# Software-pipelining the GNN phase: reordered adjacency cast, transposes, projections and layernorm across ScalarE, TensorE and VectorE

A Trainium2 kernel in raw Bass, reviewed for correctness before it was run.

## The reference

~~~python
import numpy as np
import jax
import jax.numpy as jnp
def _softmax(x, axis=-1):
    return jax.nn.softmax(x, axis=axis)
def _gelu(x):
    return jax.nn.gelu(x, approximate=True)
def _silu(x):
    return jax.nn.silu(x)
def _sigmoid(x):
    return jax.nn.sigmoid(x)
def _layernorm(x, axis=-1, eps=1e-05):
    m = jnp.mean(x, axis=axis, keepdims=True)
    v = jnp.var(x, axis=axis, keepdims=True)
    return (x - m) / jnp.sqrt(v + eps)
def _scatter_add(tgt, idx, src, axis=0):
    return tgt.at[idx].add(src)
def _segment_sum(src, seg, n):
    return jax.ops.segment_sum(src, seg, n)
kernel_name = 'mk_adj_ffn_d1_adj_r2_ae7d67'
def setup_inputs(seed: int=0):
    np.random.seed(seed)
    _w = jnp.asarray
    def _rec_inputs():
        import jax
        import jax.numpy as jnp
        _gk = jax.random.key(seed)
        x = -0.0002928 + 1 * jax.random.normal(jax.random.fold_in(_gk, 1), (16, 512, 128), jnp.float32)
        _a = jax.random.bernoulli(jax.random.fold_in(_gk, 2), 0.00390625, (16, 512, 512))
        _a = jnp.logical_or(_a, jnp.swapaxes(_a, -1, -2))
        _a = jnp.logical_or(_a, jnp.eye(512, dtype=bool))
        adj = _a.astype(jnp.int32)
        return (x, adj)
    x, adj = _rec_inputs()
    def _L0_gnn_setup():
        import jax, jax.numpy as jnp
        import numpy as np
        key = jax.random.key(seed)
        k1, k2, k3, k4 = jax.random.split(key, 4)
        B, N, F, U = (8, 1024, 128, 128)
        x = jax.random.normal(k1, (B, N, F), dtype=jnp.float32)
        adj = jax.random.randint(k2, (B, N, N), 0, 2, dtype=jnp.int32)
        W_msg = jax.random.normal(k3, (F, U), dtype=jnp.float32) / np.sqrt(F)
        W_upd = jax.random.normal(k4, (F, U), dtype=jnp.float32) / np.sqrt(F)
        bias = jnp.zeros((U,), dtype=jnp.float32)
        return {'x': x, 'adj': adj, 'W_msg': W_msg, 'W_upd': W_upd, 'bias': bias}
    _L0_gnn_all = _L0_gnn_setup()
    _L0_gnn_in = {k: v for k, v in _L0_gnn_all.items() if k in ('W_msg', 'W_upd', 'bias')}
    del _L0_gnn_all
    def _L0_ffn_setup():
        import jax, jax.numpy as jnp
        import numpy as np
        TOP_K = 2
        LN_EPS = 1e-05
        key = jax.random.key(seed)
        ks = jax.random.split(key, 8)
        B, S, D, E, H = (16, 512, 128, 8, 512)
        x = jax.random.normal(ks[0], (B, S, D), dtype=jnp.float32)
        Wr = jax.random.normal(ks[1], (D, E), dtype=jnp.float32) * 0.1
        br = jnp.zeros((E,), dtype=jnp.float32)
        ln_g = jnp.ones((E, D), dtype=jnp.float32)
        ln_b = jnp.zeros((E, D), dtype=jnp.float32)
        W1 = jax.random.normal(ks[2], (E, D, H), dtype=jnp.float32) * (1.0 / np.sqrt(D))
        b1 = jnp.zeros((E, H), dtype=jnp.float32)
        W2 = jax.random.normal(ks[3], (E, H, D), dtype=jnp.float32) * (1.0 / np.sqrt(H))
        b2 = jnp.zeros((E, D), dtype=jnp.float32)
        return {'x': x, 'Wr': Wr, 'br': br, 'ln_g': ln_g, 'ln_b': ln_b, 'W1': W1, 'b1': b1, 'W2': W2, 'b2': b2}
    _L0_ffn_all = _L0_ffn_setup()
    _L0_ffn_in = {k: v for k, v in _L0_ffn_all.items() if k in ('Wr', 'br', 'ln_g', 'ln_b', 'W1', 'b1', 'W2', 'b2')}
    del _L0_ffn_all
    return {'x': x, 'adj': adj, 'L0_gnn_W_msg': _L0_gnn_in['W_msg'], 'L0_gnn_W_upd': _L0_gnn_in['W_upd'], 'L0_gnn_bias': _L0_gnn_in['bias'], 'L0_ffn_Wr': _L0_ffn_in['Wr'], 'L0_ffn_br': _L0_ffn_in['br'], 'L0_ffn_ln_g': _L0_ffn_in['ln_g'], 'L0_ffn_ln_b': _L0_ffn_in['ln_b'], 'L0_ffn_W1': _L0_ffn_in['W1'], 'L0_ffn_b1': _L0_ffn_in['b1'], 'L0_ffn_W2': _L0_ffn_in['W2'], 'L0_ffn_b2': _L0_ffn_in['b2']}
def reference(x, adj, L0_gnn_W_msg, L0_gnn_W_upd, L0_gnn_bias, L0_ffn_Wr, L0_ffn_br, L0_ffn_ln_g, L0_ffn_ln_b, L0_ffn_W1, L0_ffn_b1, L0_ffn_W2, L0_ffn_b2):
    import jax
    import jax.numpy as jnp
    def _L0_gnn_ref(x, adj, W_msg, W_upd, bias):
        import jax, jax.numpy as jnp
        import numpy as np
        a = adj.astype(x.dtype)
        h = jnp.einsum('bnf,fu->bnu', x, W_msg)
        msg_sum = jnp.einsum('bij,biu->bju', a, h)
        deg = jnp.sum(a, axis=1)
        messages = jnp.where(deg[..., None] > 0, msg_sum / jnp.maximum(deg, 1.0)[..., None], 0.0)
        out = jnp.einsum('bnf,fu->bnu', x, W_upd) + messages + bias
        return jax.nn.relu(out)
    def _L0_ffn_ref(x, Wr, br, ln_g, ln_b, W1, b1, W2, b2):
        import jax, jax.numpy as jnp
        import numpy as np
        TOP_K = 2
        LN_EPS = 1e-05
        B, S, D = x.shape
        N = B * S
        xt = x.reshape(N, D)
        logits = xt @ Wr + br
        probs = jax.nn.softmax(logits, axis=-1)
        top_p, top_idx = jax.lax.top_k(probs, TOP_K)
        weights = top_p / top_p.sum(axis=-1, keepdims=True)
        mu = xt.mean(axis=-1, keepdims=True)
        var = ((xt - mu) ** 2).mean(axis=-1, keepdims=True)
        xn = (xt - mu) * jax.lax.rsqrt(var + LN_EPS)
        xe = xn[None, :, :] * ln_g[:, None, :] + ln_b[:, None, :]
        h = jax.nn.gelu(jnp.einsum('end,edh->enh', xe, W1) + b1[:, None, :], approximate=False)
        y = jnp.einsum('enh,ehd->end', h, W2) + b2[:, None, :]
        y_tok = jnp.transpose(y, (1, 0, 2))
        sel = jnp.take_along_axis(y_tok, top_idx[:, :, None], axis=1)
        out = (weights[:, :, None] * sel).sum(axis=1)
        return out.reshape(B, S, D)
    x = x + _L0_gnn_ref(_layernorm(x, axis=-1), adj, L0_gnn_W_msg, L0_gnn_W_upd, L0_gnn_bias)
    x = x + _L0_ffn_ref(_layernorm(x, axis=-1), L0_ffn_Wr, L0_ffn_br, L0_ffn_ln_g, L0_ffn_ln_b, L0_ffn_W1, L0_ffn_b1, L0_ffn_W2, L0_ffn_b2)
    return x
_drawn_inputs = setup_inputs
def setup_inputs(seed=0):
    import zlib
    import numpy as np
    out = dict(_drawn_inputs(seed))
    spreads = {'L0_gnn_bias': (0.0, 0.1),
     'L0_ffn_br': (0.0, 0.1),
     'L0_ffn_ln_g': (1.0, 0.2),
     'L0_ffn_ln_b': (0.0, 0.1),
     'L0_ffn_b1': (0.0, 0.1),
     'L0_ffn_b2': (0.0, 0.1)}
    factors = {}
    for name, (base, spread) in spreads.items():
        noise = np.random.default_rng([zlib.crc32(name.encode()), seed]).standard_normal(out[name].shape)
        drawn = base * np.exp(spread * noise) if base else spread * noise
        out[name] = jnp.asarray(drawn.astype(out[name].dtype))
    for name, factor in factors.items():
        out[name] = (out[name] * factor).astype(out[name].dtype)
    return out
~~~

## The kernel before

This version passed the check below.

~~~python
from contextlib import ExitStack
import concourse.bass as bass
from concourse import mybir
ALU = mybir.AluOpType
ACT = mybir.ActivationFunctionType
AX_X = mybir.AxisListType.X
F32 = mybir.dt.float32
F16 = mybir.dt.float16
I32 = mybir.dt.int32
U32 = mybir.dt.uint32
P = 128
GROUPS = (6, 6, 4)
TILE = 256
EPS = 1e-5
BIG = 3e38
RSQRT_SEED = 1597463007.0
def kernel_body(nc, x, adj, W_msg, W_upd, bias, Wr, br, ln_g, ln_b, W1, b1, W2, b2, out):
    B, S, D = x.shape
    E, _, H = W1.shape
    TB = S // P
    HB = H // P
    Q = TILE // P
    assert D == P and sum(GROUPS) == B and all(n % 2 == 0 and n > 2 for n in GROUPS)
    G = len(GROUPS)
    B0 = [sum(GROUPS[:g]) for g in range(G)]
    NTOK = [n * TB for n in GROUPS]
    NTILE = [2 * n * S // TILE + E - 1 for n in GROUPS]
    K0 = [sum(NTILE[:g]) for g in range(G)]
    NMAX = max(NTOK)
    SHIFT = TILE.bit_length() - 1
    ctx = ExitStack()
    with ctx:
        def sb(name, shape, dt):
            return ctx.enter_context(nc.sbuf_tensor(name, shape, dt))
        def psum(name, shape):
            return ctx.enter_context(nc.psum_tensor(name, shape, F32))
        def sem(name):
            return ctx.enter_context(nc.semaphore(name))
        rows_d = [nc.dram_tensor(f"rows_{g}", (NTILE[g] * TILE, 2 * D), F16, kind="Internal").ap() for g in range(G)]
        outs_d = [nc.dram_tensor(f"outs_{g}", (NTILE[g] * TILE, D), F32, kind="Internal").ap() for g in range(G)]
        ident = sb("ident", [P, P], F32)
        ident16 = sb("ident16", [P, P], F16)
        before = sb("before", [P, P], F16)
        ones16 = sb("ones16", [P, P], F16)
        ones = sb("ones", [P, NMAX * E], F32)
        desc = sb("desc", [P, E], F32)
        tile_no = sb("tile_no", [P, max(NTILE)], F32)
        wgnn = sb("wgnn", [P, 2 * D], F32)
        bias_bc = sb("bias_bc", [P, D], F32)
        wr = sb("wr", [P, E], F32)
        br_bc = sb("br_bc", [P, E], F32)
        b2_bc = sb("b2_bc", [P, E * D], F32)
        vecs = sb("vecs", [2 * E + E * HB, D], F32)
        vecsT = sb("vecsT", [P, 2 * E + E * HB], F32)
        b1p = sb("b1p", [P, E * HB], F32)
        w1s = sb("w1s", [P, 2, E * H], F16)
        w2s = sb("w2s", [P, 2, E * H], F16)
        stage1 = sb("stage1", [P, 2, H], F32)
        stage2 = sb("stage2", [P, 2, H], F32)
        zero = sb("zero", [P, 2048], F16)
        xs = sb("xs", [P, B * TB, D], F32)
        shared = sb("shared", [P, 2 * 2 * NMAX * D], F32)
        used = [0]
        def carve(words):
            used[0] += words
            assert used[0] <= 2 * 2 * NMAX * D
            return shared[:, used[0] - words:used[0]]
        adj_raw = carve(2 * TB * S).bitcast(I32).rearrange("p (a t j) -> p a t j", a=2, t=TB)
        a16 = carve(TB * S).bitcast(F16).rearrange("p (a t j) -> p a t j", a=2, t=TB)
        xn = carve(2 * TB * D).rearrange("p (a t f) -> p a t f", a=2, t=TB)
        xnT = carve(2 * TB * P).rearrange("p (a n) -> p a n", a=2)
        haug = carve(TB * (2 * D + 2)).bitcast(F16).rearrange("p (a t f) -> p a t f", a=2, t=TB)
        upd = carve(2 * TB * D).rearrange("p (a t f) -> p a t f", a=2, t=TB)
        gsum = carve(TB * D).rearrange("p (t f) -> p t f", t=TB)
        yg = shared[:].rearrange("p (a c t f) -> p a c t f", a=2, c=2, f=D)
        dmax = sb("dmax", [P, TB], F32)
        drec = sb("drec", [P, TB], F32)
        rdeg = sb("rdeg", [P, TB], F32)
        st = sb("st", [P, NMAX, 6], F32)
        mean = sb("mean", [P, NMAX], F32)
        var = sb("var", [P, NMAX], F32)
        rstd = sb("rstd", [P, NMAX], F32)
        rstd2 = sb("rstd2", [P, NMAX], F32)
        sA = sb("sA", [P, NMAX], F32)
        sB = sb("sB", [P, NMAX], F32)
        sI = sb("sI", [P, NMAX], I32)
        xh = sb("xh", [P, 2, NMAX, 2 * D], F16)
        lg = sb("lg", [P, NMAX, E], F32)
        cand = sb("cand", [P, NMAX, E], F32)
        pick1 = sb("pick1", [P, NMAX, E], F32)
        pick2 = sb("pick2", [P, NMAX, E], F32)
        top1 = sb("top1", [P, NMAX], F32)
        top2 = sb("top2", [P, NMAX], F32)
        key = sb("key", [P, NMAX], F32)
        mask = sb("mask", [P, E, NMAX], F16)
        run = sb("run", [P, E * NMAX], F32)
        pos = sb("pos", [P, E, NMAX], F32)
        cnt = sb("cnt", [P, E], F32)
        tiles_i = sb("tiles_i", [P, E], I32)
        tiles = sb("tiles", [P, E], F32)
        tend = sb("tend", [P, E], F32)
        off = sb("off", [P, E], F32)
        cmpt = sb("cmpt", [1, max(NTILE), E], F32)
        tile_exp = sb("tile_exp", [1, sum(NTILE)], I32)
        slot = sb("slot", [P, 2, B * TB], U32)
        ediff = sb("ediff", [P, NMAX], F32)
        eexp = sb("eexp", [P, NMAX], F32)
        eden = sb("eden", [P, NMAX], F32)
        wt = sb("wt", [P, 2, B * TB], F32)
        xrow = sb("xrow", [P, 2, Q * 2 * D], F16)
        xsT = sb("xsT", [P, 2, 2 * TILE], F16)
        act = sb("act", [P, 2, HB, TILE], F32)
        ht = sb("ht", [P, 2, 2, HB, TILE], F16)
        yrow = sb("yrow", [P, 2, Q, D], F32)
        ps_a = psum("ps_a", [P, HB, TILE])
        ps_b = psum("ps_b", [P, HB, TILE])
        ps_h = [ps_a, ps_b]
        ps_t = psum("ps_t", [P, 512])
        ps_y = [psum(f"ps_y{i}", [P, 512]) for i in range(2)]
        ps_w = psum("ps_w", [P, 512])
        ps_lg = ps_y[0]
        ps_t16 = ps_t[:, 0:TILE].bitcast(F16)
        const_dma = sem("const_dma")
        vecs_dma = sem("vecs_dma")
        x_loaded = [sem(f"x_loaded{g}") for g in range(G)]
        adj_loaded = [sem(f"adj_loaded{i}") for i in range(2)]
        w1_loaded = [sem(f"w1_loaded{i}") for i in range(2)]
        w2_loaded = [sem(f"w2_loaded{i}") for i in range(2)]
        zeroed = sem("zeroed")
        consts_made = sem("consts_made")
        zero_made = sem("zero_made")
        chain = sem("chain")
        adj_cast = sem("adj_cast")
        ln_ready = sem("ln_ready")
        turned = sem("turned")
        turn_copied = sem("turn_copied")
        hu_done = sem("hu_done")
        h_hi_ready = sem("h_hi_ready")
        h_ready = sem("h_ready")
        msg_done = sem("msg_done")
        deg_step = sem("deg_step")
        msg_scaled = sem("msg_scaled")
        x1_ready = sem("x1_ready")
        logits_done = sem("logits_done")
        row_hi_ready = sem("row_hi_ready")
        row_lo_ready = sem("row_lo_ready")
        mask_ready = sem("mask_ready")
        ranks_done = sem("ranks_done")
        diff_ready = sem("diff_ready")
        exp_ready = sem("exp_ready")
        routed = sem("routed")
        scattered = [sem(f"scattered{g}") for g in range(G)]
        vecs_turned = sem("vecs_turned")
        vecs_ready = sem("vecs_ready")
        w1_hi = sem("w1_hi")
        w2_hi = sem("w2_hi")
        w1_lo = sem("w1_lo")
        w2_lo = sem("w2_lo")
        b1_done = sem("b1_done")
        weights_ready = sem("weights_ready")
        rows_loaded = [sem(f"rows_loaded{i}") for i in range(2)]
        rows_turned = sem("rows_turned")
        rows_ready = sem("rows_ready")
        hid_done = sem("hid_done")
        act_ready = sem("act_ready")
        act_hi_ready = sem("act_hi_ready")
        act_lo_ready = sem("act_lo_ready")
        y_done = sem("y_done")
        y_copied = sem("y_copied")
        y_stored = [sem(f"y_stored{i}") for i in range(2)]
        gathered = [sem(f"gathered{g}") for g in range(G)]
        half_mixed = sem("half_mixed")
        mixed = sem("mixed")
        out_stored = sem("out_stored")
        PE, DVE, ACTE = mybir.EngineType.PE, mybir.EngineType.DVE, mybir.EngineType.Activation
        def batches(eng, g, step):
            b0, n = B0[g], GROUPS[g]
            step(b0, 0)
            with eng.Fori(0, (n - 2) // 2) as u:
                for p in range(2):
                    step(b0 + 1 + p + 2 * u, (1 + p) % 2)
            step(b0 + n - 1, 1)
        def ffn_tiles(eng, g, head, step):
            k0, n = K0[g], NTILE[g]
            for j in range(head):
                step(k0 + j, (k0 + j) % 2, (k0 + j) // 2)
            pairs = (n - head) // 2
            with eng.Fori(0, pairs) as u:
                for p in range(2):
                    c = k0 + head + p
                    step(c + 2 * u, c % 2, c // 2 + u)
            for j in range(head + 2 * pairs, n):
                step(k0 + j, (k0 + j) % 2, (k0 + j) // 2)
        def ffn_tiles_last_alone(eng, g, step):
            k0, n = K0[g], NTILE[g]
            head = 4 if g == 0 else 2
            head += (n - 1 - head) % 2
            for j in range(head):
                step(k0 + j, (k0 + j) % 2, (k0 + j) // 2)
            with eng.Fori(0, (n - 1 - head) // 2) as u:
                for p in range(2):
                    c = k0 + head + p
                    step(c + 2 * u, c % 2, c // 2 + u)
            step(k0 + n - 1, (k0 + n - 1) % 2, (k0 + n - 1) // 2)
        def expert_of(k, engine):
            return nc.values_load(tile_exp[0:1, bass.ds(k, 1)], engines=[engine], min_val=0, max_val=E - 1,
                                  skip_runtime_bounds_check_because="a sum of E - 1 comparisons")
        x_v = x.rearrange("b (p t) f -> p b t f", t=TB)
        out_v = out.rearrange("b (p t) f -> p b t f", t=TB)
        adj_v = adj.rearrange("b (p t) j -> p b (t j)", t=TB)
        rows_v = [r.rearrange("(j p q) c -> p j (q c)", p=P, q=Q) for r in rows_d]
        outs_v = [o.rearrange("(j p q) c -> p j (q c)", p=P, q=Q) for o in outs_d]
        block = ctx.enter_context(nc.Block())
        @block.sync
        def _(sp):
            sp.dma_start(xs[:, 0:NTOK[0], :].rearrange("p (b t) f -> p b t f", t=TB),
                         x_v[:, 0:GROUPS[0]]).then_inc(x_loaded[0], 16)
            sp.dma_start(adj_raw[:, 0].rearrange("p t j -> p (t j)"), adj_v[:, 0, :]).then_inc(adj_loaded[0], 16)
            for dst, src in ((wgnn[:, 0:D], W_msg), (wgnn[:, D:2 * D], W_upd), (wr[:], Wr),
                             (bias_bc[:], bias.rearrange("(a n) -> a n", a=1).to_broadcast((P, D))),
                             (br_bc[:], br.rearrange("(a n) -> a n", a=1).to_broadcast((P, E))),
                             (b2_bc[:], b2.rearrange("(a e) n -> a (e n)", a=1).to_broadcast((P, E * D)))):
                sp.dma_start(dst, src).then_inc(const_dma, 16)
            sp.dma_start(adj_raw[:, 1].rearrange("p t j -> p (t j)"), adj_v[:, 1, :]).then_inc(adj_loaded[1], 16)
            for dst, src in ((vecs[0:E, :], ln_g), (vecs[E:2 * E, :], ln_b),
                             (vecs[2 * E:, :], b1.rearrange("e (c p) -> (e c) p", p=P))):
                sp.dma_start(dst, src).then_inc(vecs_dma, 16)
            def load_adj(b, par):
                sp.wait_ge(adj_cast, b - 1)
                sp.dma_start(adj_raw[:, par:par + 1].rearrange("p a t j -> p a (t j)"),
                             adj_v[:, bass.ds(b, 1), :]).then_inc(adj_loaded[par], 16)
            def clear_rows(g):
                n = NTILE[g] * TILE * 2 * D
                cols = n // P
                flat = rows_d[g].rearrange("(p r) c -> p (r c)", p=P)
                at = 0
                while at < cols:
                    w = min(2048, cols - at)
                    sp.dma_start(flat[:, at:at + w], zero[:, 0:w]).then_inc(zeroed, 16)
                    at += w
            with sp.Fori(0, (GROUPS[0] - 2) // 2) as u:
                for p in range(2):
                    load_adj(2 + p + 2 * u, p)
            sp.wait_ge(zero_made, 1)
            clear_rows(0)
            for g in range(1, G):
                sp.dma_start(xs[:, TB * B0[g]:TB * B0[g] + NTOK[g], :].rearrange("p (b t) f -> p b t f", t=TB),
                             x_v[:, B0[g]:B0[g] + GROUPS[g]]).then_inc(x_loaded[g], 16)
            for p in range(2):
                load_adj(B0[1] + p, p)
            for e in range(E):
                if e >= 2:
                    sp.wait_ge(w1_lo, e - 1)
                    sp.wait_ge(w2_lo, e - 1)
                    sp.wait_ge(b1_done, e - 1)
                sp.dma_start(stage1[:, e % 2, :], W1[e]).then_inc(w1_loaded[e % 2], 16)
                sp.dma_start(stage2[:, e % 2, :].rearrange("p (c d) -> p c d", d=D),
                             W2[e].rearrange("(c p) d -> p c d", p=P)).then_inc(w2_loaded[e % 2], 16)
            for g in range(1, G):
                clear_rows(g)
            with sp.Fori(0, (B - B0[1] - 2) // 2) as u:
                for p in range(2):
                    load_adj(B0[1] + 2 + p + 2 * u, p)
            def load_rows(g, k, par):
                sp.dma_start(xrow[:, par:par + 1, :], rows_v[g][:, bass.ds(k - K0[g], 1), :])\
                    .then_inc(rows_loaded[par], 16)
            def store_y(g, k, par):
                sp.wait_ge(y_copied, k + 1)
                sp.dma_start(outs_v[g][:, bass.ds(k - K0[g], 1), :],
                             yrow[:, par:par + 1].rearrange("p a q d -> p a (q d)")).then_inc(y_stored[par], 16)
            def store_out(g):
                for b in range(B0[g], B0[g] + GROUPS[g]):
                    sp.wait_ge(mixed, b + 1)
                    sp.dma_start(out_v[:, b], xs[:, b * TB:(b + 1) * TB, :]).then_inc(out_stored, 16)
            LAG = 4
            for g in range(G):
                sp.wait_ge(scattered[g], 16 * 2 * NTOK[g])
                def step(k, par, half):
                    if not (isinstance(k, int) and k < 2):
                        sp.wait_ge(rows_turned, k - 1)
                    load_rows(g, k, par)
                    if not (isinstance(k, int) and k - K0[g] < LAG):
                        store_y(g, k - LAG, par)
                ffn_tiles(sp, g, LAG + 1, step)
                for k in range(K0[g] + NTILE[g] - LAG, K0[g] + NTILE[g]):
                    store_y(g, k, k % 2)
                if g >= 2:
                    store_out(g - 2)
            for g in range(G - 2, G):
                store_out(g)
            sp.wait_ge(out_stored, 16 * B)
        @block.gpsimd
        def _(pool):
            pool.memset(ident[:], 0.0).then_inc(consts_made, 1)
            pool.memset(ident16[:], 0.0).then_inc(consts_made, 1)
            pool.memset(before[:], 1.0).then_inc(consts_made, 1)
            pool.iota(desc[:], pattern=[[-1, E]], base=E, channel_multiplier=0,
                      allow_small_or_imprecise_dtypes=True).then_inc(consts_made, 1)
            pool.iota(tile_no[:], pattern=[[1, max(NTILE)]], base=0, channel_multiplier=0,
                      allow_small_or_imprecise_dtypes=True).then_inc(consts_made, 1)
            pool.wait_ge(consts_made, 5)
            for m in (ident, ident16):
                pool.affine_select(out=m[:], in_=m[:], compare_op=ALU.not_equal, fill=1.0, base=0,
                                   pattern=[[-1, P]], channel_multiplier=1).then_inc(consts_made, 1)
            pool.affine_select(out=before[:], in_=before[:], compare_op=ALU.is_gt, fill=0.0, base=0,
                               pattern=[[1, P]], channel_multiplier=-1).then_inc(consts_made, 1)
            n_clear = [-(-(NTILE[g] * TILE * 2 * D // P) // 2048) for g in range(G)]
            for g in range(G):
                pool.wait_ge(routed, g + 1)
                pool.wait_ge(row_hi_ready, B0[g] + GROUPS[g])
                pool.wait_ge(zeroed, 16 * (n_clear[0] if g == 0 else sum(n_clear)))
                for t in range(NTOK[g]):
                    for c in range(2):
                        pool.indirect_dma_start(
                            rows_d[g], bass.IndirectOffsetOnAxis(slot[:, c, TB * B0[g] + t:TB * B0[g] + t + 1], 0),
                            xh[:, g % 2, t, :], None).then_inc(scattered[g], 16)
            for g in range(G):
                for par in range(2):
                    pool.wait_ge(y_stored[par], 16 * ((K0[g] + NTILE[g] + 1 - par) // 2))
                if g >= 2:
                    pool.wait_ge(mixed, B0[g - 1])
                for t in range(NTOK[g]):
                    for c in range(2):
                        pool.indirect_dma_start(
                            yg[:, g % 2, c, t, :], None, outs_d[g],
                            bass.IndirectOffsetOnAxis(slot[:, c, TB * B0[g] + t:TB * B0[g] + t + 1], 0))\
                            .then_inc(gathered[g], 16)
        @block.scalar
        def _(a):
            def turn_copy(n, par):
                a.wait_ge(turned, n + 1)
                nc.scalar.activation(xnT[:, par, :], ps_t[:], ACT.Copy).then_inc(turn_copied, 1)
            for g in range(G):
                def gnn(b, par):
                    a.wait_ge(adj_loaded[par], 8 * (b - par) + 16)
                    nc.scalar.activation(a16[:, par], adj_raw[:, par], ACT.Copy).then_inc(adj_cast, 1)
                    turn_copy(b + B0[g], par)
                    a.wait_ge(hu_done, b + 1)
                    nc.scalar.activation(haug[:, par, :, 0:D], ps_a[:, :, 0:D], ACT.Copy).then_inc(h_hi_ready, 1)
                batches(a, g, gnn)
                def rows(b, par):
                    turn_copy(b + B0[g] + GROUPS[g], par)
                    j = (b - B0[g]) * TB
                    for t in range(TB):
                        i = nc.scalar.activation(xh[:, g % 2, bass.ds(j + t, 1), 0:D], xn[:, par, t:t + 1, :],
                                                 ACT.Copy, scale=rstd2[:, bass.ds(j + t, 1)])
                    i.then_inc(row_hi_ready, 1)
                if g >= 2:
                    a.wait_ge(scattered[g - 2], 16 * 2 * NTOK[g - 2])
                batches(a, g, rows)
                a.wait_ge(diff_ready, g + 1)
                nc.scalar.activation(eexp[:, 0:NTOK[g]], ediff[:, 0:NTOK[g]], ACT.Exp).then_inc(exp_ready, 1)
                if g == 0:
                    a.wait_ge(vecs_ready, 1)
                    for e in range(E):
                        a.wait_ge(w1_loaded[e % 2], 16 * (e // 2 + 1))
                        nc.scalar.activation(w1s[:, 0, e * H:(e + 1) * H], stage1[:, e % 2, :], ACT.Copy,
                                             scale=vecsT[:, e:e + 1]).then_inc(w1_hi, 1)
                        a.wait_ge(w2_loaded[e % 2], 16 * (e // 2 + 1))
                        nc.scalar.activation(w2s[:, 0, e * H:(e + 1) * H], stage2[:, e % 2, :],
                                             ACT.Copy).then_inc(w2_hi, 1)
            a.wait_ge(weights_ready, 1)
            def copy_rows(k, par):
                a.wait_ge(rows_turned, k + 1)
                nc.scalar.activation(xsT[:, par, :], ps_t16, ACT.Copy).then_inc(rows_ready, 1)
            for g in range(G):
                copy_rows(K0[g], K0[g] % 2)
                def step(k, par, half):
                    e = expert_of(k, ACTE)
                    for c in range(HB):
                        if c % 2 == 0:
                            a.wait_ge(hid_done, 2 * k + c // 2 + 1)
                        i = nc.scalar.activation(act[:, par, c, :], ps_h[par][:, c, :], ACT.Gelu,
                                                 bias=b1p[:, bass.ds(e * HB + c, 1)])
                        if c % 2 == 1:
                            i.then_inc(act_ready, 1)
                    if not (isinstance(k, int) and k == K0[g] + NTILE[g] - 1):
                        copy_rows(k + 1, 1 - par)
                ffn_tiles_last_alone(a, g, step)
        @block.tensor
        def _(pe):
            pe.wait_ge(consts_made, 8)
            pe.wait_ge(const_dma, 16 * 6)
            def turn(n, par):
                pe.wait_ge(ln_ready, n + 1)
                if not (isinstance(n, int) and n == 0):
                    pe.wait_ge(turn_copied, n)
                for t in range(TB):
                    i = pe.transpose(ps_t[:, t * P:(t + 1) * P], xn[:, par, t, :], ident[:])
                i.then_inc(turned, 1)
            for g in range(G):
                def messages(b, par):
                    pe.wait_ge(h_ready, b + 1)
                    pe.wait_ge(msg_scaled, b + 1)
                    pe.wait_ge(adj_cast, b + 1)
                    for t in range(TB):
                        for i in range(TB):
                            a_it = a16[:, par, i, :].rearrange("p (q t) -> p t q", t=TB)[:, t, :]
                            hi = (ps_b[:, t, 0:D + 1], haug[:, par, i, 0:D + 1])
                            lo = (ps_b[:, t, 0:D], haug[:, par, i, D + 2:2 * D + 2])
                            first, last = (hi, lo) if i < TB - 1 else (lo, hi)
                            pe.matmul(first[0], a_it, first[1], start=(i == 0), stop=False)
                            m = pe.matmul(last[0], a_it, last[1], start=False, stop=(i == TB - 1))
                    m.then_inc(msg_done, 1)
                def gnn(b, par):
                    turn(b + B0[g], par)
                    if not (isinstance(b, int) and b == B0[g]):
                        messages(b - 1, 1 - par)
                    pe.wait_ge(turn_copied, b + B0[g] + 1)
                    for t in range(TB):
                        m = pe.matmul(ps_a[:, t, :], xnT[:, par, t * P:(t + 1) * P], wgnn[:], start=True, stop=True)
                    m.then_inc(hu_done, 1)
                batches(pe, g, gnn)
                messages(B0[g] + GROUPS[g] - 1, 1)
                def logits(b, par):
                    pe.wait_ge(turn_copied, b + B0[g] + GROUPS[g] + 1)
                    for t in range(TB):
                        m = pe.matmul(ps_lg[:, bass.ds(((b - B0[g]) * TB + t) * E, E)],
                                      xnT[:, par, t * P:(t + 1) * P], wr[:], start=True, stop=True)
                    m.then_inc(logits_done, 1)
                def router(b, par):
                    turn(b + B0[g] + GROUPS[g], par)
                    if not (isinstance(b, int) and b == B0[g]):
                        logits(b - 1, 1 - par)
                batches(pe, g, router)
                logits(B0[g] + GROUPS[g] - 1, 1)
                pe.wait_ge(mask_ready, g + 1)
                n = E * NTOK[g]
                mk = mask[:].rearrange("p e t -> p (e t)")[:, 0:n]
                pe.matmul(ps_y[1][:, 0:n], before[:], mk, start=True, stop=True)
                pe.matmul(ps_w[:, 0:n], ones16[:], mk, start=True, stop=True).then_inc(ranks_done, 1)
                if g == 0:
                    pe.wait_ge(vecs_dma, 48)
                    nv = 2 * E + E * HB
                    pe.transpose(ps_t[:, 0:nv], vecs[:], ident[0:nv, 0:nv]).then_inc(vecs_turned, 1)
                    pe.wait_ge(vecs_ready, 1)
                    pe.wait_ge(routed, 1)
                    for e in range(E):
                        pe.wait_ge(w1_loaded[e % 2], 16 * (e // 2 + 1))
                        for c in range(HB):
                            m = pe.matmul(ps_w[:, e * HB + c:e * HB + c + 1], stage1[:, e % 2, c * P:(c + 1) * P],
                                          vecsT[:, E + e:E + e + 1], start=True, stop=True)
                        m.then_inc(b1_done, 1)
                    pe.wait_ge(weights_ready, 1)
            pe.wait_ge(routed, G)
            def turn_rows(k, par, half):
                pe.wait_ge(rows_loaded[par], 16 * half + 16)
                for part in range(2):
                    for q in range(Q):
                        c = (part * Q + q) * P
                        i = pe.transpose(ps_t16[:, c:c + P], xrow[:, par, (q * 2 + part) * D:(q * 2 + part + 1) * D],
                                         ident16[:])
                i.then_inc(rows_turned, 1)
            HALVES = ((0, 0), (0, 1), (1, 0))
            def down(k, par):
                e = expert_of(k, PE)
                for q in range(Q):
                    for c in range(HB):
                        if q == 0 and c % 2 == 0:
                            pe.wait_ge(act_lo_ready, 2 * k + c // 2 + 1)
                        for w, d in HALVES:
                            m = pe.matmul(ps_y[par][:, q * D:(q + 1) * D], ht[:, par, d, c, q * P:(q + 1) * P],
                                          w2s[:, w, bass.ds(e * H + c * P, D)],
                                          start=(c == 0 and (w, d) == (0, 0)), stop=(c == HB - 1 and w == 1))
                m.then_inc(y_done, 1)
            for g in range(G):
                turn_rows(K0[g], K0[g] % 2, K0[g] // 2)
                def step(k, par, half):
                    pe.wait_ge(rows_ready, k + 1)
                    e = expert_of(k, PE)
                    for c in range(HB):
                        for w, d in HALVES:
                            m = pe.matmul(ps_h[par][:, c, :], w1s[:, w, bass.ds(e * H + c * P, P)],
                                          xsT[:, par, d * TILE:(d + 1) * TILE], start=((w, d) == (0, 0)), stop=(w == 1))
                        if c % 2 == 1:
                            m.then_inc(hid_done, 1)
                    if not (isinstance(k, int) and k == K0[g] + NTILE[g] - 1):
                        turn_rows(k + 1, 1 - par, half + par)
                    if not (isinstance(k, int) and k == K0[g]):
                        down(k - 1, 1 - par)
                ffn_tiles_last_alone(pe, g, step)
                last = K0[g] + NTILE[g] - 1
                down(last, last % 2)
        @block.vector
        def _(v):
            steps = [0]
            def link(ins):
                steps[0] += 1
                ins.then_inc(chain, 1)
                v.wait_ge(chain, steps[0])
            def statistics(n, j0):
                with v.Fori(0, n // TB) as u:
                    for t in range(TB):
                        i = v.bn_stats(st[:, bass.ds(u * TB + t, 1), :].rearrange("p a s -> p (a s)"),
                                       xs[:, bass.ds(j0 + u * TB + t, 1), :].rearrange("p a f -> p (a f)"))
                v.drain()
                v.tensor_tensor(sA[:, 0:n], st[:, 0:n, 1], st[:, 0:n, 4], ALU.subtract)
                v.tensor_tensor(mean[:, 0:n], st[:, 0:n, 1], st[:, 0:n, 4], ALU.add)
                link(v.tensor_tensor(var[:, 0:n], st[:, 0:n, 2], st[:, 0:n, 5], ALU.add))
                v.scalar_tensor_tensor(out=sB[:, 0:n], in0=sA[:, 0:n], scalar=0.25, in1=sA[:, 0:n],
                                       op0=ALU.mult, op1=ALU.mult)
                link(v.tensor_scalar(mean[:, 0:n], mean[:, 0:n], 0.5, None, ALU.mult))
                link(v.scalar_tensor_tensor(out=var[:, 0:n], in0=var[:, 0:n], scalar=1.0 / D, in1=sB[:, 0:n],
                                            op0=ALU.mult, op1=ALU.add))
                inv_sqrt(rstd, var, n)
            def inv_sqrt(y, val, n):
                link(v.tensor_scalar(sA[:, 0:n], val[:, 0:n], EPS, None, ALU.add))
                link(v.tensor_scalar(sI[:, 0:n], sA[:, 0:n].bitcast(I32), 1, None, ALU.logical_shift_right))
                link(v.tensor_scalar(y[:, 0:n].bitcast(I32), sI[:, 0:n], -1.0, RSQRT_SEED, ALU.mult, ALU.add))
                for _ in range(4):
                    link(v.tensor_tensor(sB[:, 0:n], y[:, 0:n], y[:, 0:n], ALU.mult))
                    link(v.scalar_tensor_tensor(out=sB[:, 0:n], in0=sB[:, 0:n], scalar=-0.5, in1=sA[:, 0:n],
                                                op0=ALU.mult, op1=ALU.mult))
                    link(v.scalar_tensor_tensor(out=y[:, 0:n], in0=sB[:, 0:n], scalar=1.5, in1=y[:, 0:n],
                                                op0=ALU.add, op1=ALU.mult))
            def normalise(n, par, j, jg):
                if not (isinstance(n, int) and n < 2):
                    v.wait_ge(turned, n - 1)
                for t in range(TB):
                    i = v.tensor_scalar(xn[:, par, t:t + 1, :], xs[:, bass.ds(j + t, 1), :],
                                        mean[:, bass.ds(jg + t, 1)], rstd[:, bass.ds(jg + t, 1)],
                                        ALU.subtract, ALU.mult)
                i.then_inc(ln_ready, 1)
            v.memset(zero[:].bitcast(I32), 0).then_inc(zero_made, 1)
            v.memset(gsum[:, 0, 0:1], 0.0).then_inc(msg_scaled, 1)
            v.memset(ones16[:], 1.0).then_inc(row_lo_ready, 1)
            v.memset(ones[:], 1.0).then_inc(x1_ready, 1)
            for par in range(2):
                i = v.memset(haug[:, par, :, D:D + 1], 1.0)
            link(i)
            for g in range(G):
                b0, nb, nt, j0 = B0[g], GROUPS[g], NTOK[g], TB * B0[g]
                v.wait_ge(x_loaded[g], 16)
                if g == 0:
                    v.wait_ge(const_dma, 16 * 6)
                statistics(nt, j0)
                normalise(2 * b0, 0, j0, 0)
                def aggregate(b, par):
                    v.wait_ge(msg_done, b + 1)
                    v.tensor_scalar(dmax[:], ps_b[:, :, D], 1.0, None, ALU.max).then_inc(deg_step, 1)
                    v.wait_ge(deg_step, 3 * b + 1)
                    v.reciprocal(drec[:], dmax[:]).then_inc(deg_step, 1)
                    v.wait_ge(deg_step, 3 * b + 2)
                    v.scalar_tensor_tensor(out=rdeg[:], in0=ps_b[:, :, D], scalar=0.0, in1=drec[:],
                                           op0=ALU.is_gt, op1=ALU.mult).then_inc(deg_step, 1)
                    v.wait_ge(deg_step, 3 * b + 3)
                    v.wait_ge(x1_ready, b + 1)
                    for t in range(TB):
                        i = v.scalar_tensor_tensor(out=gsum[:, t, :], in0=ps_b[:, t, 0:D], scalar=rdeg[:, t:t + 1],
                                                   in1=upd[:, par, t, :], op0=ALU.mult, op1=ALU.add)
                    i.then_inc(msg_scaled, 1)
                    v.wait_ge(msg_scaled, b + 2)
                    v.scalar_tensor_tensor(out=xs[:, bass.ds(b * TB, TB), :], in0=gsum[:], scalar=0.0,
                                           in1=xs[:, bass.ds(b * TB, TB), :], op0=ALU.max, op1=ALU.add)\
                        .then_inc(x1_ready, 1)
                def gnn(b, par):
                    v.wait_ge(h_hi_ready, b + 1)
                    v.tensor_tensor(haug[:, par, :, D + 2:2 * D + 2], ps_a[:, :, 0:D], haug[:, par, :, 0:D],
                                    ALU.subtract)
                    v.tensor_tensor(upd[:, par], ps_a[:, :, D:2 * D],
                                    bias_bc[:].rearrange("p (a f) -> p a f", a=1).to_broadcast((P, TB, D)), ALU.add)\
                        .then_inc(h_ready, 1)
                    if not (isinstance(b, int) and b == b0 + nb - 1):
                        normalise(b + b0 + 1, 1 - par, (b + 1) * TB, (b + 1 - b0) * TB)
                    if not (isinstance(b, int) and b == b0):
                        aggregate(b - 1, 1 - par)
                batches(v, g, gnn)
                aggregate(b0 + nb - 1, 1)
                v.drain()
                statistics(nt, j0)
                link(v.tensor_tensor(sB[:, 0:nt], rstd[:, 0:nt], rstd[:, 0:nt], ALU.mult))
                link(v.tensor_tensor(var[:, 0:nt], var[:, 0:nt], sB[:, 0:nt], ALU.mult))
                inv_sqrt(rstd2, var, nt)
                def low(b, par):
                    v.wait_ge(row_hi_ready, b + 1)
                    j = (b - b0) * TB
                    for t in range(TB):
                        i = v.scalar_tensor_tensor(out=xh[:, g % 2, bass.ds(j + t, 1), D:2 * D],
                                                   in0=xn[:, par, t:t + 1, :], scalar=rstd2[:, bass.ds(j + t, 1)],
                                                   in1=xh[:, g % 2, bass.ds(j + t, 1), 0:D],
                                                   op0=ALU.mult, op1=ALU.subtract)
                    i.then_inc(row_lo_ready, 1)
                if g >= 2:
                    v.wait_ge(scattered[g - 2], 16 * 2 * NTOK[g - 2])
                def router(b, par):
                    if not (isinstance(b, int) and b == b0):
                        v.wait_ge(row_lo_ready, b)
                    normalise(b + b0 + nb, par, b * TB, (b - b0) * TB)
                    if not (isinstance(b, int) and b == b0):
                        low(b - 1, 1 - par)
                batches(v, g, router)
                low(b0 + nb - 1, 1)
                v.wait_ge(logits_done, b0 + nb)
                L, C, O1, O2 = (m[:, 0:nt, :] for m in (lg, cand, pick1, pick2))
                m1, m2, kk = (m[:, 0:nt] for m in (top1, top2, key))
                def over_e(m):
                    return m.rearrange("p (t a) -> p t a", a=1).to_broadcast((P, nt, E))
                def over_t(m):
                    return m.rearrange("p (a e) -> p a e", a=1).to_broadcast((P, nt, E))
                link(v.tensor_tensor(L, ps_lg[:, 0:nt * E].rearrange("p (t e) -> p t e", e=E), over_t(br_bc[:]), ALU.add))
                for top, onehot in ((m1, O1), (m2, O2)):
                    link(v.tensor_reduce(top, L, AX_X, ALU.max))
                    link(v.tensor_tensor(C, L, over_e(top), ALU.is_equal))
                    link(v.tensor_tensor(C, C, over_t(desc[:]), ALU.mult))
                    link(v.tensor_reduce(kk, C, AX_X, ALU.max))
                    link(v.tensor_tensor(onehot, over_t(desc[:]), over_e(kk), ALU.is_equal))
                    if onehot is O1:
                        link(v.scalar_tensor_tensor(out=L, in0=O1, scalar=-BIG, in1=L, op0=ALU.mult, op1=ALU.add))
                v.tensor_tensor(ediff[:, 0:nt], m2, m1, ALU.subtract).then_inc(diff_ready, 1)
                n = E * nt
                mk = mask[:].rearrange("p e t -> p (e t)")[:, 0:n].rearrange("p (e t) -> p e t", e=E)
                v.tensor_tensor(mk, O1.rearrange("p t e -> p e t"), O2.rearrange("p t e -> p e t"), ALU.add)\
                    .then_inc(mask_ready, 1)
                ex, ed = eexp[:, 0:nt], eden[:, 0:nt]
                v.wait_ge(exp_ready, g + 1)
                link(v.tensor_scalar(ed, ex, 1.0, None, ALU.add))
                link(v.reciprocal(wt[:, 0, j0:j0 + nt], ed))
                link(v.tensor_tensor(wt[:, 1, j0:j0 + nt], ex, wt[:, 0, j0:j0 + nt], ALU.mult))
                v.wait_ge(ranks_done, g + 1)
                rn = run[:, 0:n].rearrange("p (e t) -> p e t", e=E)
                ps = pos[:].rearrange("p e t -> p (e t)")[:, 0:n].rearrange("p (e t) -> p e t", e=E)
                link(v.tensor_tensor_scan(run[:, 0:n], ones[:, 0:n], ps_w[:, 0:n], 0.0, ALU.mult, ALU.add))
                link(v.tensor_copy(tend[:], rn[:, :, nt - 1]))
                link(v.tensor_tensor(rn, rn, ps_w[:, 0:n].rearrange("p (e t) -> p e t", e=E), ALU.subtract))
                link(v.tensor_tensor(cnt[:], tend[:], rn[:, :, 0], ALU.subtract))
                link(v.tensor_scalar(tiles_i[:], cnt[:], float(TILE - 1), None, ALU.add))
                link(v.tensor_scalar(tiles_i[:], tiles_i[:], SHIFT, None, ALU.logical_shift_right))
                link(v.tensor_copy(tiles[:], tiles_i[:]))
                link(v.tensor_tensor_scan(tend[:], ones[:, 0:E], tiles[:], 0.0, ALU.mult, ALU.add))
                link(v.tensor_tensor(off[:], tend[:], tiles[:], ALU.subtract))
                link(v.scalar_tensor_tensor(out=off[:], in0=off[:], scalar=float(TILE), in1=rn[:, :, 0],
                                            op0=ALU.mult, op1=ALU.subtract))
                link(v.tensor_tensor(ps, rn, off[:].rearrange("p (e a) -> p e a", a=1).to_broadcast((P, E, nt)), ALU.add))
                link(v.tensor_tensor(ps, ps, ps_y[1][:, 0:n].rearrange("p (e t) -> p e t", e=E), ALU.add))
                for c, onehot in ((0, O1), (1, O2)):
                    link(v.tensor_tensor(C, onehot, ps.rearrange("p e t -> p t e"), ALU.mult))
                    link(v.tensor_reduce(kk, C, AX_X, ALU.add))
                    link(v.tensor_copy(slot[:, c, j0:j0 + nt], kk))
                ntile = NTILE[g]
                cm = cmpt[:, 0:ntile, 0:E - 1]
                link(v.tensor_tensor(cm, tile_no[0:1, 0:ntile].rearrange("p (k a) -> p k a", a=1)
                                     .to_broadcast((1, ntile, E - 1)),
                                     tend[0:1, 0:E - 1].rearrange("p (a e) -> p a e", a=1)
                                     .to_broadcast((1, ntile, E - 1)), ALU.is_ge))
                link(v.tensor_reduce(eden[0:1, 0:ntile] if ntile <= NMAX else run[0:1, 0:ntile], cm, AX_X, ALU.add))
                v.tensor_copy(tile_exp[0:1, K0[g]:K0[g] + ntile],
                              eden[0:1, 0:ntile] if ntile <= NMAX else run[0:1, 0:ntile]).then_inc(routed, 1)
                if g == 0:
                    v.wait_ge(vecs_turned, 1)
                    v.tensor_copy(vecsT[:], ps_t[:, 0:2 * E + E * HB]).then_inc(vecs_ready, 1)
                    v.wait_ge(vecs_ready, 1)
                    for e in range(E):
                        v.wait_ge(w1_hi, e + 1)
                        v.scalar_tensor_tensor(out=w1s[:, 1, e * H:(e + 1) * H], in0=stage1[:, e % 2, :],
                                               scalar=vecsT[:, e:e + 1], in1=w1s[:, 0, e * H:(e + 1) * H],
                                               op0=ALU.mult, op1=ALU.subtract).then_inc(w1_lo, 1)
                        v.wait_ge(w2_hi, e + 1)
                        v.tensor_tensor(w2s[:, 1, e * H:(e + 1) * H], stage2[:, e % 2, :],
                                        w2s[:, 0, e * H:(e + 1) * H], ALU.subtract).then_inc(w2_lo, 1)
                    v.wait_ge(b1_done, E)
                    v.tensor_tensor(b1p[:], ps_w[:, 0:E * HB], vecsT[:, 2 * E:2 * E + E * HB], ALU.add)\
                        .then_inc(weights_ready, 1)
            v.wait_ge(routed, G)
            def copy_y(k, par, half):
                e = expert_of(k, DVE)
                if not (isinstance(k, int) and k < 2):
                    v.wait_ge(y_stored[par], 16 * half)
                v.wait_ge(y_done, k + 1)
                v.tensor_tensor(yrow[:, par], ps_y[par][:, 0:Q * D].rearrange("p (q d) -> p q d", q=Q),
                                b2_bc[:, bass.ds(e * D, D)].rearrange("p (a d) -> p a d", a=1)
                                .to_broadcast((P, Q, D)), ALU.add).then_inc(y_copied, 1)
            def mix(g):
                v.wait_ge(gathered[g], 16 * 2 * NTOK[g])
                for b in range(B0[g], B0[g] + GROUPS[g]):
                    for c in range(2):
                        for t in range(TB):
                            j = b * TB + t
                            i = v.scalar_tensor_tensor(out=xs[:, j, :], in0=yg[:, g % 2, c, j - TB * B0[g], :],
                                                       scalar=wt[:, c, j:j + 1], in1=xs[:, j, :],
                                                       op0=ALU.mult, op1=ALU.add)
                        if c == 0:
                            i.then_inc(half_mixed, 1)
                            v.wait_ge(half_mixed, b + 1)
                    i.then_inc(mixed, 1)
            for g in range(G):
                def step(k, par, half):
                    for h in range(2):
                        v.wait_ge(act_ready, 2 * k + h + 1)
                        v.tensor_copy(ht[:, par, 0, 2 * h:2 * h + 2, :], act[:, par, 2 * h:2 * h + 2, :])\
                            .then_inc(act_hi_ready, 1)
                        v.wait_ge(act_hi_ready, 2 * k + h + 1)
                        v.tensor_tensor(ht[:, par, 1, 2 * h:2 * h + 2, :], act[:, par, 2 * h:2 * h + 2, :],
                                        ht[:, par, 0, 2 * h:2 * h + 2, :], ALU.subtract).then_inc(act_lo_ready, 1)
                    if not (isinstance(k, int) and k == K0[g]):
                        copy_y(k - 1, 1 - par, half - (1 - par))
                ffn_tiles_last_alone(v, g, step)
                last = K0[g] + NTILE[g] - 1
                copy_y(last, last % 2, last // 2)
                if g >= 1:
                    mix(g - 1)
            mix(G - 1)
_INS = ['x', 'adj', 'L0_gnn_W_msg', 'L0_gnn_W_upd', 'L0_gnn_bias', 'L0_ffn_Wr', 'L0_ffn_br', 'L0_ffn_ln_g',
        'L0_ffn_ln_b', 'L0_ffn_W1', 'L0_ffn_b1', 'L0_ffn_W2', 'L0_ffn_b2']
def kernel(**inputs):
    import numpy as np
    import concourse.bacc as bacc
    from concourse import mybir as mb
    from concourse.bass_utils import run_bass_kernel_spmd
    nc = bacc.Bacc("TRN2", target_bir_lowering=False, num_devices=1)
    arrays, args = {}, []
    for name in _INS:
        a = np.ascontiguousarray(inputs[name])
        arrays[f"in_{name}"] = a
        args.append(nc.dram_tensor(f"in_{name}", a.shape, mb.dt.from_np(a.dtype), kind="ExternalInput").ap())
    out = nc.dram_tensor("out", inputs["x"].shape, mb.dt.float32, kind="ExternalOutput").ap()
    kernel_body(nc, *args, out)
    r = run_bass_kernel_spmd(nc, [arrays], core_ids=[0])
    return r.results[0]["out"]
~~~

## The change

The change takes the per-batch GNN chain out of strict sequence. In the step that projects batch b, batch b+1 is also normalised, transposed, copied out of PSUM and has its adjacency cast to fp16. TensorE issues the projection of batch b ahead of the messages of batch b-1, so ScalarE and VectorE can split `ps_a` while the long message matmuls run. Prologue calls before each group's loop start the first batch. Two new waits, on `h_ready` and `msg_done`, replace orderings that the old instruction order gave implicitly.

~~~diff
--- before.py
+++ after.py
@@ -330,14 +330,21 @@
             def turn_copy(n, par):
                 a.wait_ge(turned, n + 1)
                 nc.scalar.activation(xnT[:, par, :], ps_t[:], ACT.Copy).then_inc(turn_copied, 1)
             for g in range(G):
-                def gnn(b, par):
+                def cast(b, par):
                     a.wait_ge(adj_loaded[par], 8 * (b - par) + 16)
                     nc.scalar.activation(a16[:, par], adj_raw[:, par], ACT.Copy).then_inc(adj_cast, 1)
-                    turn_copy(b + B0[g], par)
+                def gnn(b, par):
                     a.wait_ge(hu_done, b + 1)
                     nc.scalar.activation(haug[:, par, :, 0:D], ps_a[:, :, 0:D], ACT.Copy).then_inc(h_hi_ready, 1)
+                    if not (isinstance(b, int) and b == B0[g] + GROUPS[g] - 1):
+                        turn_copy(b + B0[g] + 1, 1 - par)
+                        if not (isinstance(b, int) and b == 0):
+                            a.wait_ge(msg_done, b)
+                        cast(b + 1, 1 - par)
+                cast(B0[g], 0)
+                turn_copy(2 * B0[g], 0)
                 batches(a, g, gnn)
                 def rows(b, par):
                     turn_copy(b + B0[g] + GROUPS[g], par)
                     j = (b - B0[g]) * TB
@@ -402,15 +409,19 @@
                             pe.matmul(first[0], a_it, first[1], start=(i == 0), stop=False)
                             m = pe.matmul(last[0], a_it, last[1], start=False, stop=(i == TB - 1))
                     m.then_inc(msg_done, 1)
                 def gnn(b, par):
-                    turn(b + B0[g], par)
+                    pe.wait_ge(turn_copied, b + B0[g] + 1)
                     if not (isinstance(b, int) and b == B0[g]):
-                        messages(b - 1, 1 - par)
-                    pe.wait_ge(turn_copied, b + B0[g] + 1)
+                        pe.wait_ge(h_ready, b)
                     for t in range(TB):
                         m = pe.matmul(ps_a[:, t, :], xnT[:, par, t * P:(t + 1) * P], wgnn[:], start=True, stop=True)
                     m.then_inc(hu_done, 1)
+                    if not (isinstance(b, int) and b == B0[g] + GROUPS[g] - 1):
+                        turn(b + B0[g] + 1, 1 - par)
+                    if not (isinstance(b, int) and b == B0[g]):
+                        messages(b - 1, 1 - par)
+                turn(2 * B0[g], 0)
                 batches(pe, g, gnn)
                 messages(B0[g] + GROUPS[g] - 1, 1)
                 def logits(b, par):
                     pe.wait_ge(turn_copied, b + B0[g] + GROUPS[g] + 1)
@@ -553,16 +564,16 @@
                     v.scalar_tensor_tensor(out=xs[:, bass.ds(b * TB, TB), :], in0=gsum[:], scalar=0.0,
                                            in1=xs[:, bass.ds(b * TB, TB), :], op0=ALU.max, op1=ALU.add)\
                         .then_inc(x1_ready, 1)
                 def gnn(b, par):
+                    if not (isinstance(b, int) and b == b0 + nb - 1):
+                        normalise(b + b0 + 1, 1 - par, (b + 1) * TB, (b + 1 - b0) * TB)
                     v.wait_ge(h_hi_ready, b + 1)
                     v.tensor_tensor(haug[:, par, :, D + 2:2 * D + 2], ps_a[:, :, 0:D], haug[:, par, :, 0:D],
                                     ALU.subtract)
                     v.tensor_tensor(upd[:, par], ps_a[:, :, D:2 * D],
                                     bias_bc[:].rearrange("p (a f) -> p a f", a=1).to_broadcast((P, TB, D)), ALU.add)\
                         .then_inc(h_ready, 1)
-                    if not (isinstance(b, int) and b == b0 + nb - 1):
-                        normalise(b + b0 + 1, 1 - par, (b + 1) * TB, (b + 1 - b0) * TB)
                     if not (isinstance(b, int) and b == b0):
                         aggregate(b - 1, 1 - par)
                 batches(v, g, gnn)
                 aggregate(b0 + nb - 1, 1)
~~~

## The check

The check is the build for the chip, then a run in the instruction-level simulator with its race detector on. The run must end, and the outputs must be finite and agree with the reference within bounds. The ways it can end:

A. it passes
B. a data race: two accesses to the same memory (SBUF, PSUM or DRAM) that nothing orders, a PSUM bank conflict among them
C. a semaphore race: a wait that different increments can meet, or an increment or clear that is not ordered with a wait and can change what the wait sees
D. deadlock or hang: instructions wait on each other for ever, whether the build finds the cycle, the simulator stops, or the run times out
E. NaN or inf turns up in an output or on the way
F. wrong values: finite, but they differ from the reference by more than the check allows
G. a read of memory that was never written or still holds another tile's data, or an access out of bounds
H. the build refuses the kernel: no space, an operand or instruction that the hardware rules do not allow, or a check of the builder such as low-precision accumulation
I. the chip stops the program with an error

## The review, before the run

All `B0` values (0, 6, 12) and group sizes (6, 6, 4) are even, so `par` equals b mod 2 throughout. `batches` passes an int for the first and last batch, so the `isinstance` guards take effect exactly there.

**`a16` (least trusted).** The cast now runs one batch early: in ScalarE `gnn(b)`, `cast(b + 1, 1 - par)` overwrites the buffer that `messages(b-1)` reads. `a.wait_ge(msg_done, b)` requires messages 0..b-1, which is exactly that reader. It is skipped only at b=0, where `a16[1]` has no reader yet. At b=6 it needs `msg_done` 6, reached by `messages(5)` at the end of group 0. The prologue `cast(B0[g], 0)` replaces data of `messages(B0-2)`. ScalarE has already passed router `turned` waits, which TensorE raises after all that group's messages.

**`adj_raw`.** The threshold `8 * (b - par) + 16` for batch 6 is 64, four loads on parity 0. `load_adj` still waits `adj_cast >= b-1`, the cast of b-2. Batches 6 and 7 are queued before the weight loop, so group 1's prologue does not depend on later loads.

**`ps_a`.** The projection formerly followed `messages(b-1)`, whose `h_ready` wait protected the bank. The new `pe.wait_ge(h_ready, b)` restores this. `h_ready` is raised by VectorE's second read of `ps_a`, and VectorE waited on `h_hi_ready`, so ScalarE's read is covered too. The first batch of a group skips the wait, but the previous group's last `messages` already waited for that value. No two engines share the bank unordered.

**`haug`.** ScalarE writes `[par]` after `hu_done >= b+1`. TensorE order is projection(b-1), turn(b), messages(b-2), projection(b), so `hu_done` b+1 implies messages(b-2) has finished. VectorE's low half follows through `h_hi_ready`.

**`xnT`, `ps_t`, `xn`.** `turn_copy(b+B0+1, 1-par)` follows `hu_done` b+1, so projection(b-1), past a group's first batch the last reader of that half, is done. `turn(n)` still waits `turn_copied >= n`. `normalise(n)` still waits `turned >= n-1`, the transpose of n-2. Across groups, the row and low passes have finished with `xn`.

**`ps_b`, `upd`, `gsum`.** `messages(b)` still needs `msg_scaled >= b+1`, meaning aggregate(b-1). `aggregate(b)` is ordered after the `upd` write through `h_ready`, messages and `msg_done`.

**Deadlock, steady trip b.**
- TensorE projection(b) needs turn_copy(b), from ScalarE `gnn(b-1)`, and `h_ready` b, from VectorE `gnn(b-1)`.
- `turn(b+B0+1)` needs `ln_ready` b+B0+2. The moved `normalise` supplies it at the start of VectorE `gnn(b)`, before that engine waits on `h_hi_ready`.
- `messages(b-1)` needs `adj_cast` b, raised by ScalarE `gnn(b-2)` or the prologue, and `msg_scaled` b, raised in VectorE `gnn(b-1)`.
- ScalarE's `msg_done >= b` therefore needs nothing ScalarE has yet to issue. VectorE's `aggregate(b-1)` needs only those same messages.

No cycle appears. The last trip skips turn, copy, cast and normalise, and the tail messages find cast(last) already done in `gnn(last-1)`.

**Counts.** Group 0 makes one prologue plus five in-loop turns, copies and casts: six each. The router continues at n = 2·B0 + GROUPS[g], so every counter arrives unchanged. Each semaphore keeps its sole producing engine; ScalarE and TensorE merely add waits.

**Build, bounds and numerics.** No new tensors, semaphores or operand shapes. Waits on a symbolic `b` already existed (`row_lo_ready`). `normalise` reaches at most batch last. The arithmetic and the order of accumulation into `ps_b` are unchanged. The Trainium skill's PSUM page says a `first_mm` clears bits for the whole bank in the written quadrants. Each `ps_a` output is a single complete matmul, and `ps_b` keeps its issue order, so moving them is harmless.

**`shared` aliasing with `yg`.** Gathers begin only in the FFN phase, after every cast and normalise.

Chances: A 94%, B 2.5%, C 0.5%, D 1.5%, E 0.2%, F 0.6%, G 0.3%, H 0.3%, I 0.1%.

Forecast: A

## The result

The version passed the check.

## Which parts matter

Each of these was run through the same check:

- the change without its part at lines 334 to 340 (from `def gnn(b, par):`) of the kernel before: failed with a data race ("RaceCondition: Single-core race (core 0) / WRITE(shared) without proper synchronization with prior op READ(shared) which is PE instruction #22, but this WRITE is only synchronized with PE instructions through #16. / Prior Instruction I-2463 :  PE Matmult out=[dt.float32@ps_b_set:[[1024, 128], [1, 128]]] in=[dt.float16@shared_set+16514:[[24576, 128], [1, 128]], dt.float16@shared_set+8192:[[24576, 128], [4, 128]]] start_tensor_calc=False stop_tensor_calc=False tile_size=(128, 128) tile_position=(0, 0) ")
- the change without its part at lines 406 to 409 (from `turn(b + B0[g], par)`) of the kernel before: failed with a data race ("PsumBankConflict: PSUM bank conflict (core 0): Activation READ(ps_t) and the earlier PE WRITE(ps_t) both use PSUM bank 4, partitions 0-31, and nothing orders them: the earlier instruction is PE instruction #8 and engine Activation is only synchronized with PE instructions through #4. Two engines may not access one 2048-byte PSUM bank within the same 32-partition quadrant at the same time, reads included and whether or not their bytes overlap (here partitions 0-127 on PE and 0-127 on Activation): the bank is one single-ported RAM per partition and the har")
- the change without its part at lines 413 to 413 (from `batches(pe, g, gnn)`) of the kernel before: deadlocked ("DeadlockException: Deadlock detected! / simulate(): machine quiescent with 27 timeline(s) still parked — deadlock: /   core 0 I-1222: parked on SemWait { wait: SyncWait { sync_type: semaphore, id: 117, ant_name: Some("turned"), wait_mode: sem_ge_imm, wait_value: Some(1), wait_reg: None }, receive_overhead_ns: 8 }")

## Why

The change moves work of batch b+1 ahead of the messages of batch b-1. Two orderings that came free from the old TensorE order must then be stated outright.

**`a16`.** The old order issued `messages(b-1)` before projection(b), so ScalarE's `hu_done` wait also proved the messages had finished. The new order issues projection(b) first. The run without the ScalarE part at lines 334 to 340 shows the loss.

Count one TensorE instruction per `pe.transpose` or `pe.matmul` call:
- prologue turn(0) is #1–4 and projection(0) is #5–8;
- turn(1) is #9–12 and projection(1) is #13–16;
- turn(2) is #17–20, and messages(0) starts at #21.

The reported READ is #22, the second message matmul. Offset 8192 in fp16 is `a16[:, 0]`, and 16514 is the low half of `haug[:, 0, 0]`. The WRITE is ordered only through #16, which is `hu_done` reaching 2. That fits the old ScalarE code casting batch 2 into `a16[:, 0]` straight after batch 1's `haug` copy. The quoted text does not name the writing instruction; this comes from the count.

In the passing version `a.wait_ge(msg_done, b)` stands before `cast(b + 1, 1 - par)` and orders that write after messages(b-1). By reading, dropping it or asking for b-1 would reopen the race, because the `turned` wait of turn_copy(2) reaches only #20. That single line was not run alone.

**`ps_a`.** Projection(b) overwrites banks from which VectorE reads batch b-1. Previously `messages(b-1)`, with its wait `h_ready >= b`, stood in front. Now `pe.wait_ge(h_ready, b)` does the work.

The other waits ahead of projection(b) do not reach VectorE's reads. `turn_copied` covers only ScalarE, whose `haug` copy precedes that turn copy. `ln_ready` is now raised before VectorE touches `ps_a`. Without the line, VectorE's reads and the projection would share banks unordered (not run).

**The run without lines 406 to 409** does not test that line. It restores the old head of `gnn` while the new tail and prologue stay, so turn(0) is issued twice. The first is #1–4 and the second #5–8. For n = 0, `turn` skips its `turn_copied` wait, so ScalarE's read of `ps_t` is ordered through #4 while #8 writes. The message names exactly these numbers. It shows that the prologue and the new head belong together.

**The run without the part at line 413** removes the prologue turn and the in-loop turns and messages.
- In ScalarE's code order, `cast(B0[g], 0)` is followed by `turn_copy(2 * B0[g], 0)`, which waits for `turned >= 1`.
- In TensorE's code order, the first `gnn` step opens with `pe.wait_ge(turn_copied, b + B0[g] + 1)`. The first remaining `turn` stands later, in `router`.

So ScalarE waits for a turn behind TensorE's wait, and TensorE waits for a copy behind ScalarE's wait. The printed parked wait is `turned` at value 1; TensorE's side is read from the code.

**Group edges.** The last trip skips the look-ahead, so group 0 has one prologue turn plus five, the same six as before. For n > 0, `turn(n)` still waits for `turn_copied >= n`, and the router starts at the same n.

**Not settled.** No run shown leaves out the VectorE move of `normalise`. By reading, its old place would still complete, since ScalarE copies `haug` before waiting for the next turn (not run). Nothing shows whether the new order is faster.

## On a chip

The simulator pass does not measure the overlap that the change is for, and nothing shown gives a time on a chip. The Trainium skill's PSUM page says that a collision of engines on one bank and quadrant makes the run end in an error status and that colliding readers mostly get wrong data, so the `ps_a` handover rests on the `h_ready` wait; no chip run is shown.

## The review in hindsight

The forecast was right. The deciding steps were the two that asked what the old instruction order had supplied for free. The first was "`a.wait_ge(msg_done, b)` requires messages 0..b-1, which is exactly that reader". The second was that projection "formerly followed `messages(b-1)`, whose `h_ready` wait protected the bank".

The run without the ScalarE part supports the first: `hu_done` at 2 reaches only TensorE #16, while messages(0) begins at #21. No run isolates the second; code reading supports it.

The deadlock section also holds. It places the `normalise` supply, the turn copy and the cast in each engine's order before concluding that ScalarE's `msg_done` wait needs nothing ScalarE has yet to issue and that no cycle appears.

One small gap is real. For `xnT` the review covers only the in-loop `turn_copy(b+B0+1, 1-par)`. The prologue `turn_copy(2 * B0[g], 0)` of a later group overwrites a half last read by the previous group's `logits`, and that reader is not named. It is safe: TensorE issues those logits before the new prologue turn, and ScalarE waits for `turned`. The earlier `diff_ready` wait, behind `logits_done`, orders it as well.

## What to carry to other kernels

When work is reordered within one engine, check each semaphore wait elsewhere for what it proved only through the old order: `hu_done` stopped proving that the messages had read `a16`, and the run with the old ScalarE code raced. Each such lost proof needs some other wait that reaches the true reader, as `msg_done` and `h_ready` do here. Treat the prologue, the loop head and the loop tail of a software pipeline as one change. Keeping only some of them either issued a transpose twice and collided in `ps_t`, or issued none and deadlocked.
